# A change to a kernel

A Trainium2 kernel in raw Bass. Each change is traced through the code before it is run; then its result is given, and at the end why.

## The inputs

From the reference program:

~~~python
kernel_name = 'mk_gnn_resnorm_d4_gnn_r32_4dd994'
~~~

The reference program's inputs, by name, type and shape:

~~~text
x: float32 [3125, 64]
src: int32 [103125]
dst: int32 [103125]
edge_attr_3: float32 [103125, 3]
edge_attr_64: float32 [103125, 64]
L0_gnn_W: float32 [64, 128]
L0_gnn_attn_l: float32 [2, 64]
L0_gnn_attn_r: float32 [2, 64]
L0_gnn_bn_gamma: float32 [64]
L0_gnn_bn_beta: float32 [64]
L1_gnn_W_fc: float32 [256, 64]
L1_gnn_mu: float32 [4, 3]
L1_gnn_inv_sigma: float32 [4, 3]
L1_gnn_bias: float32 [64]
L3_gnn_W: float32 [64, 64]
L3_gnn_att_src: float32 [64]
L3_gnn_att_dst: float32 [64]
L3_gnn_bias: float32 [64]
~~~

## The kernel

This version passes the check below. Parts that the changes do not touch are left out, as marked.

~~~python
from contextlib import ExitStack
import concourse.bass as bass
from concourse import mybir
F32 = mybir.dt.float32
I32 = mybir.dt.int32
I16 = mybir.dt.int16
BF16 = mybir.dt.bfloat16
ALU = mybir.AluOpType
ACT = mybir.ActivationFunctionType
AX = mybir.AxisListType.X
N = 3125
E = 103125
D = 64
P = 128
J = 810
EP = P * J
NP = 125
NK = N // NP
G = 18
U = 5
NG = J // G
IT = NG // U
BIG = 1e37
EPS = 1e-5
SLOPE = 0.2
ROWW = [132, 256, 64, 66]
UNITS = [2, 4, 1, 1]
CORRW = [132, 64, 64, 66]
CH = [65, 64, 64, 65]
CHUNKS = [(0, 6), (6, 13), (13, 19), (19, 25)]
C = [0, 2, 4, 4]
GP = [G - c for c in C]
AHEAD = [0, 1, 1, 2]
LOTS = 5
LB = NK // LOTS
DVE_LOTS = [0, 3, 4, 4]
DRING = 5
class Step:
    def __init__(self, eng, sem):
        self.eng, self.sem, self.total, self.local, self.it, self.per = eng, sem, 0, 0, None, 0
    def link(self, ins):
        ins.then_inc(self.sem, 1)
        self.local += 1
        if self.it is None:
            self.total, self.local = self.total + 1, 0
            self.eng.wait_ge(self.sem, self.total)
        else:
            self.eng.wait_ge(self.sem, self.it * self.per + (self.total + self.local))
    def enter(self, it, per):
        self.it, self.per, self.local = it, per, 0
    def leave(self, iterations):
        assert self.local == self.per, (self.local, self.per)
        self.total += iterations * self.per
        self.it, self.local = None, 0
def gnn(nc, x, src, src_t, dst, attr3, attr64, w0, attn_l, attn_r, gamma, beta,
        w1, mu, inv_sigma, bias1, w3, att_src, att_dst, bias3, out):
    with ExitStack() as ctx:
        def sb(name, shape, dt=F32):
            return ctx.enter_context(nc.sbuf_tensor(name, shape, dt))
        def dram(name, shape, dt=F32):
            return nc.dram_tensor(name, shape, dt, kind="Internal").ap()
        def sem(name):
            return ctx.enter_context(nc.semaphore(name))
# ... lines 64 to 70 left out
        ring = ring_big[:, 0:U * G * 65].rearrange("p (s j f) -> p s j f", s=U, j=G)
# ... lines 72 to 74 left out
        wz = sb("wz", [P, 4, 65 * (G + 1)])
# ... lines 76 to 81 left out
        dec = dec_run[:, 0:2, :]
# ... lines 83 to 85 left out
        RROW = 2 * G * 132
# ... lines 87 to 89 left out
        def hot(l, i):
            n = LB * C[l] * P // 2
            if l == 1:
                space, o = (before_loops, i * n) if i < 3 else (rows_big, 2 * G * 256 + (i - 3) * n)
            else:
                space, o = rows_big, 2400 + i * n
            return space[0:NP, o:o + n].bitcast(BF16).rearrange("p (b e) -> p b e", b=LB)
        ends = rows_big[0:NP, 0:NK * 256]
        er_mx = sb("er_mx", [P, 2 * J + 2 * (J + 1)])
# ... lines 99 to 103 left out
        keep = sb("keep", [P, J])
        gauss = sb("gauss", [P, 4, J])
        dot = sb("dot", [P, 2, G])
        def spare(l):
            return er_mx[0:NP, :] if l == 1 else gauss[0:NP, :, :].rearrange("p k j -> p (k j)")
        def split(l):
            return spare(l)[:, 0:NK * 96].bitcast(BF16).rearrange("p (k t f) -> p k t f", k=NK, t=3)
        def srow16(l, slot):
            n = C[l] * 65
            o = slot % U % 3 * n
            return xw[:, :, :].rearrange("p k f -> p (k f)")[:, o:o + n].bitcast(I16).rearrange("p (c e) -> p c e", c=C[l])[:, :, 0:P]
        def srow32(l):
            if l == 1:
                return spare(1)[:, NK * 96:NK * 96 + C[1] * P].bitcast(I32)
            return er[0:NP, 1, 0:C[l] * P].bitcast(I32)
        logit = sb("logit", [P, 2, G])
        wexp_in = sb("wexp_in", [P, U, 2, 2, G])
        wexp = sb("wexp", [P, U, 2, 2, G])
        idx = sb("idx", [P, U, G], I32)
        dst_i = sb("dst_i", [P, J + 1], I32)
# ... lines 124 to 163 left out
        att3 = sb("att3", [D, 2])
        vecs = sb("vecs", [P, 6, D])
        feat_b = sb("feat_b", [NP, 4, D])
        mu_b = sb("mu_b", [P, 12])
        inv_b = sb("inv_b", [P, 12])
        mi_b = sb("mi_b", [P, 12])
        carry_t = sb("carry_t", [P, 4, P + 1])
        mc = sb("mc", [P, 2, P + 1])
        cexp_in = sb("cexp_in", [P, 2, 2, P])
        cexp = sb("cexp", [P, 2, 2, P])
        tail_s = sb("tail_s", [P, 2, P])
        carry = sb("carry", [P, 256])
        st = sb("st", [NP, 12, NK])
        bn = sb("bn", [NP, 3, D])
        parts = prod_tail[0:NP, :].rearrange("p (c f) -> p c f", f=D)
        eps = sb("eps", [P, 1])
        zero = sb("zero", [P, 1])
        nexp_in = sb("nexp_in", [NP, 3, 2, NK])
        nexp = sb("nexp", [NP, 3, 2, NK])
        loop_logit = sb("loop_logit", [NP, NK])
        pt = [ctx.enter_context(nc.psum_tensor(f"pt{i}", [P, 512], F32)) for i in range(2)]
        pa = [ctx.enter_context(nc.psum_tensor(f"pa{i}", [P, 512], F32)) for i in range(4)]
        pb = [ctx.enter_context(nc.psum_tensor(f"pb{i}", [P, 512], F32)) for i in range(2)]
        dve_step = sem("dve_step")
        preset, dst_loaded, w_loaded, x_loaded, attr3_loaded = (sem(n) for n in (
            "preset", "dst_loaded", "w_loaded", "x_loaded", "attr3_loaded"))
        iota_done, total_ready, ident_ready = sem("iota_done"), sem("total_ready"), sem("ident_ready")
        dstf_ready, dst_stored, cross_ready = sem("dstf_ready"), sem("dst_stored"), sem("cross_ready")
        drow = [sem(f"drow{i}") for i in range(DRING)]
        drow_used, starts_ready, starts_stored, next_loaded, put_ready = (sem(n) for n in (
            "drow_used", "starts_ready", "starts_stored", "next_loaded", "put_ready"))
        zero_ready, zeroed, diag_ready, rows_bcast = (sem(n) for n in (
            "zero_ready", "zeroed", "diag_ready", "rows_bcast"))
        wt_psum, wt_copied, att_ready, vec_psum, vec_ready = (sem(n) for n in (
            "wt_psum", "wt_copied", "att_ready", "vec_psum", "vec_ready"))
        gauss_in, gauss_sq, gauss_sum, gauss_ready = (sem(n) for n in (
            "gauss_in", "gauss_sq", "gauss_sum", "gauss_ready"))
        ern_ready, ern_stored, er_first_in, er_put, er_loaded = (sem(n) for n in (
            "ern_ready", "ern_stored", "er_first_in", "er_put", "er_loaded"))
        x_ready, x_stored, sel_ready, negc_psum = (sem(n) for n in (
            "x_ready", "x_stored", "sel_ready", "negc_psum"))
# ... lines 205 to 209 left out
        w_ready = {l: sem(f"w_ready{l}") for l in (0, 3)}
        dec_ready = [sem(f"dec_ready{l}") for l in range(4)]
        scanned = [sem(f"scanned{l}") for l in range(4)]
        rows_copied = [sem(f"rows_copied{l}") for l in range(4)]
        row_free = [[sem(f"row_free{l}_{r}") for r in range(2)] for l in range(4)]
        tail_ready, tails_t, exp_in, exp_ready, carry_scanned, carry_back, carry_ready = (sem(n) for n in (
            "tail_ready", "tails_t", "exp_in", "exp_ready", "carry_scanned", "carry_back", "carry_ready"))
        corr_psum, corr_copied = sem("corr_psum"), sem("corr_copied")
        ends_in = [sem(f"ends_in{c}") for c in range(len(CHUNKS))]
        proj_read = sem("proj_read")
        agg_ready, agg_t, agg_tc, proj_done, stat_ready, stat_sum, sqrt_in, sqrt_out = (sem(n) for n in (
            "agg_ready", "agg_t", "agg_tc", "proj_done", "stat_ready", "stat_sum", "sqrt_in", "sqrt_out"))
        out_stored = sem("out_stored")
        split_ready = {l: sem(f"split_ready{l}") for l in (1, 2, 3)}
        srow_loaded = {l: sem(f"srow_loaded{l}") for l in (1, 2, 3)}
        srow_ready = {l: sem(f"srow_ready{l}") for l in (1, 2, 3)}
        hot_ready = {l: sem(f"hot_ready{l}") for l in (1, 2, 3)}
        hot_diff = {l: sem(f"hot_diff{l}") for l in (1, 2, 3)}
        hot_made = {l: sem(f"hot_made{l}") for l in (1, 2, 3)}
        hot_used = {l: sem(f"hot_used{l}") for l in (1, 2, 3)}
        filled = {l: sem(f"filled{l}") for l in (1, 2, 3)}
        assert NG == U * IT and J == G * NG
        def wz3(k, ch=65):
            return wz[:, k, :].rearrange("p (f j) -> p f j", f=65)[:, 0:ch, :]
        def dec3(k, ch=65):
            return dec[:, k, :].rearrange("p (f j) -> p f j", f=65)[:, 0:ch, :]
        def run3(k, ch=65):
            return run[:, k, :].rearrange("p (f j) -> p f j", f=65)[:, 0:ch, :]
        def row_slot(l, r):
            w = ROWW[l]
            return rows_big[:, r * G * w:(r + 1) * G * w].rearrange("p (j c) -> p j c", c=w)
        def run_store(l, g):
            return run_tab[l][0:EP, :].rearrange("(p j) c -> p j c", j=J)[:, bass.ds(g * G, G), :]
        def bank_blocks(l):
            per = 512 // CORRW[l]
            return [(b, min(b + per, NK)) for b in range(0, NK, per)]
        def chunk_of(k):
            return next(c for c, (b0, b1) in enumerate(CHUNKS) if b0 <= k < b1)
        ROUNDS = [sum(len(bank_blocks(m)) for m in range(l)) for l in range(5)]
        NPROJ = [1, 2, 0, 1]
        PROJ_READS = [0, len(CHUNKS), 2 * len(CHUNKS), 2 * len(CHUNKS)]
        SOFT = (0, 3)
        BATCHES, BATCH0 = [], []
        for l in range(4):
# ... lines 254 to 261 left out
        COPIES = [2, 1, 1, 2]
        CREDIT = [4, 2, 1, 2]
        ROW_USES = [(0, 3), (0, 2), (1, 3), (1, 2), (2, 3)]
        def fetch_bank(c):
            return (pa + pb)[c]
        def rows_in(l):
            return 16 * (IT * sum(GP[:l]) + GP[l])
        def agg_of(l):
            if l == 1:
                return ends[:, :].rearrange("p (k c) -> p k c", k=NK)
            w = 128 if l == 0 else 64
            return wz[0:NP, :, :].rearrange("p a c -> p (a c)")[:, 0:NK * w].rearrange("p (k c) -> p k c", k=NK)
        block = ctx.enter_context(nc.Block())
        @block.sync
        def _(sp):
            def load_indices(l, g, s):
                sp.wait_ge(slot_free[l], g + 1)
                sp.dma_start(idx[:, s, :], src.rearrange("(p j) -> p j", j=J)[:, bass.ds(g * G, G)]
                             ).then_inc(idx_loaded[s], 16)
                if l == 0:
                    sp.dma_start(bond[:, s, :],
                                 attr64.rearrange("(p j) f -> p (j f)", j=J)[:, bass.ds(g * (G * D), G * D)]
                                 ).then_inc(bond_loaded[s], 16)
            dst2 = dst.rearrange("(p j) -> p j", j=J)
# ... lines 286 to 318 left out
            def store_er():
                sp.dma_start(er_tab.rearrange("(p k) h -> p k h", k=NK), er_n[:, :, :]).then_inc(ern_stored, 16)
            def load_er(n):
                sp.wait_ge(er_put, 16 * NK * n)
                sp.dma_start(er_raw, er_edges[0:EP, :].rearrange("(p j) h -> p j h", j=J)).then_inc(er_loaded, 16)
# ... lines 324 to 361 left out
        def _(pool):
# ... lines 363 to 369 left out
            def fetch_dst_rows():
                pool.wait_ge(dst_stored, 16)
                pool.wait_ge(cross_ready, 1)
                for k in range(NK):
                    if k >= DRING:
                        pool.wait_ge(drow_used, k - DRING + 1)
                    nc.gpsimd.indirect_dma_start(
                        drows[:, k % DRING, :], None, dst_rows,
                        bass.IndirectOffsetOnAxis(ap=bound_i[:, k:k + 1], axis=0)).then_inc(drow[k % DRING], 16)
            def gather_group(l, loads, s):
                pool.wait_ge(idx_loaded[s], loads + 16 * IT * l)
                nc.gpsimd.nop(nofuse=True)
                for j in range(GP[l]):
                    nc.gpsimd.indirect_dma_start(
                        ring[:, s, j, 0:D], None, x_tab[l],
                        bass.IndirectOffsetOnAxis(ap=idx[:, s, j:j + 1], axis=0)).then_inc(gathered[s], 16)
            def scatter_er(n):
                pool.wait_ge(ern_stored, 16 * n)
                if n == 1:
                    pool.wait_ge(put_ready, 1)
                    pool.wait_ge(zeroed, 80)
                for k in range(NK):
                    nc.gpsimd.indirect_dma_start(
                        er_edges, bass.IndirectOffsetOnAxis(ap=put_i[:, k:k + 1], axis=0),
                        er_n[:, k, :], None).then_inc(er_put, 16)
                nc.gpsimd.indirect_dma_start(
                    er_first[:, :], None, er_tab,
                    bass.IndirectOffsetOnAxis(ap=dst_i[:, 1:2], axis=0)).then_inc(er_first_in, 16)
            for l in range(4):
                if l > 0:
                    pool.wait_ge(x_stored, 16 * l)
                if l in SOFT:
                    gather_group(l, 16, 0)
                    if l == 0:
# ... lines 404 to 406 left out
                    for s in range(2 if l == 0 else 1, U):
                        gather_group(l, 16, s)
                with nc.gpsimd.Fori(1 if l in SOFT else 0, IT) as it:
                    for s in range(U):
                        gather_group(l, it * 16 + 16, s)
                pool.wait_ge(row_free[l][0], 16 * (3 * IT + 1))
                pool.wait_ge(row_free[l][1], 16 * (2 * IT + 1))
                for k in range(NK):
                    nc.gpsimd.indirect_dma_start(
                        ends[:, k * ROWW[l]:(k + 1) * ROWW[l]], None, run_tab[l],
                        bass.IndirectOffsetOnAxis(ap=end_i[:, k:k + 1], axis=0)).then_inc(ends_in[chunk_of(k)], 16)
        @block.scalar
        def _(act):
            act.wait_ge(w_loaded, 16 * 15)
            nc.scalar.mul(wst0h[:, :], wst0[:, :], 0.5).then_inc(wt_copied, 1)
            act.wait_ge(wt_psum, 1)
            nc.scalar.copy(w0t[:, :], pb[0][:, 0:D]).then_inc(wt_copied, 1)
            nc.scalar.copy(w3t[:, :], pb[0][0:D, D:2 * D]).then_inc(wt_copied, 1)
            nc.scalar.copy(wst1[:, :, :], pb[0][:, 2 * D:4 * D].rearrange("p (a o) -> p a o", a=2)
                           ).then_inc(wt_copied, 1)
            nc.scalar.copy(w1t[:, :, :], pb[0][0:D, 4 * D:8 * D].rearrange("p (k o) -> p k o", k=4)).then_inc(wt_copied, 1)
            act.wait_ge(vec_psum, 1)
            nc.scalar.copy(vecs[:, :, :], pb[1][:, 0:6 * D].rearrange("p (v f) -> p v f", v=6)).then_inc(vec_ready, 1)
            act.wait_ge(gauss_in, 1)
            act.wait_ge(attr3_loaded, 16)
            for k in range(4):
                if k >= 2:
                    act.wait_ge(gauss_sum, k - 1)
                for d in range(3):
                    nc.scalar.activation(squares[:, k % 2, d, :], pseudo[:, :, d], ACT.Square,
                                         bias=mi_b[:, 3 * k + d:3 * k + d + 1],
                                         scale=inv_b[:, 3 * k + d:3 * k + d + 1]).then_inc(gauss_sq, 1)
            act.wait_ge(gauss_sum, 4)
            nc.scalar.activation(gauss[:, :, :], gauss[:, :, :], ACT.Exp, scale=-0.5).then_inc(gauss_ready, 1)
            def decays(l, g, s):
                act.wait_ge(scanned[l], g * UNITS[l] + 1)
                if l in SOFT:
                    for h in range(UNITS[l]):
                        nc.scalar.copy(dec3(h)[:, :, 1:G + 1],
                                       wexp[:, s, 1, h:h + 1, :].broadcast_to([P, 65, G])).then_inc(dec_ready[l], 1)
                else:
                    flag = keep if l == 1 else neg
                    nc.scalar.copy(dec3(s % 2, D)[:, :, 1:G + 1],
                                   flag[:, bass.ds(g * G, G)].rearrange("p (a j) -> p a j", a=1)
                                   .broadcast_to([P, D, G])).then_inc(dec_ready[l], 1)
            def store_rows(l, g, it, s):
                before, per = ROW_USES[s]
                units, ch, stride = UNITS[l], CH[l], ROWW[l] // UNITS[l]
                slot = row_slot(l, s % 2)
                act.wait_ge(row_free[l][s % 2], it * (16 * per) + 16 * (before + 1))
                for k in range(units):
                    act.wait_ge(scanned[l], g * units + (k + 2))
                    nc.scalar.copy(slot[:, :, k * stride:k * stride + ch],
                                   run3(k % 2, ch)[:, :, 1:G + 1].rearrange("p f j -> p j f")
                                   ).then_inc(rows_copied[l], 1)
                    if l in SOFT:
                        nc.scalar.copy(slot[:, :, k * stride + 65:k * stride + 66],
                                       mxv[:, k, bass.ds(g * G + 1, G)].rearrange("p (j a) -> p j a", a=1)
                                       ).then_inc(rows_copied[l], 1)
                act.wait_ge(rows_copied[l], g * (units * COPIES[l]) + (units * COPIES[l] + CREDIT[l]))
                act.dma_start(run_store(l, g), slot).then_inc(row_free[l][s % 2], 16)
            def load_srow(l, n):
                act.dma_start(srow32(l), src_t[bass.ds(n * G + GP[l], C[l]), :].rearrange("c e -> (c e)")
                              .partition_broadcast(NP)).then_inc(srow_loaded[l], 16)
            def convert_srow(l, n, slot):
                act.wait_ge(srow_loaded[l], n * 16 + 16)
                act.wait_ge(hot_ready[l], n * DVE_LOTS[l] + DVE_LOTS[l])
                nc.scalar.copy(srow16(l, slot), srow32(l).rearrange("p (c e) -> p c e", c=C[l])
                               ).then_inc(srow_ready[l], 1)
                act.wait_ge(srow_ready[l], n + 1)
                if not isinstance(n, int) or n + 1 < NG:
                    load_srow(l, n + 1)
            def hot_lots(l, n, slot):
                for i in range(DVE_LOTS[l], LOTS):
                    act.wait_ge(hot_used[l], n * LOTS + (i + 1))
                    for b in range(LB):
                        k = i * LB + b
                        nc.scalar.activation(hot(l, i)[:, b, :].rearrange("p (c e) -> p c e", c=C[l]),
                                             srow16(l, slot), ACT.Abs, bias=nid[:, k:k + 1],
                                             scale=-1.0).then_inc(hot_diff[l], 1)
                    done = (LOTS - DVE_LOTS[l]) * LB
                    act.wait_ge(hot_diff[l], n * done + (i - DVE_LOTS[l] + 1) * LB)
                    nc.scalar.activation(hot(l, i), hot(l, i), ACT.Relu, bias=ones[0:NP, 0:1],
                                         scale=-1.0).then_inc(hot_made[l], 1)
            rounds = exps = roots = batch = 0
            def node_exp(t, shape_in):
                act.wait_ge(exp_in, exps + 1)
                nc.scalar.activation(t, shape_in, ACT.Exp).then_inc(exp_ready, 1)
            def node_sqrt(t, sums=None, scale=1.0 / D, bias=eps):
                act.wait_ge(sqrt_in, roots + 1)
                nc.scalar.activation(t, t if sums is None else sums, ACT.Sqrt, scale=scale,
                                     bias=bias[0:NP, :]).then_inc(sqrt_out, 1)
            for l in range(4):
                units = UNITS[l]
                nc.scalar.sem_inc(row_free[l][0], 16)
                nc.scalar.sem_inc(row_free[l][1], 16)
                nc.scalar.sem_inc(rows_copied[l], CREDIT[l])
                ahead = AHEAD[l]
                if ahead:
                    nc.scalar.sem_inc(hot_ready[l], 2 * DVE_LOTS[l])
                    load_srow(l, 0)
                    act.wait_ge(split_ready[l], 1)
                    for n in range(ahead + 1):
                        convert_srow(l, n, n)
                        hot_lots(l, n, n)
                def act_group(it, s):
                    g = it * U + s
                    more = ahead and (not isinstance(g, int) or g + ahead + 1 < NG)
                    if more:
                        convert_srow(l, g + (ahead + 1), s + ahead + 1)
                    if l in SOFT:
                        act.wait_ge(logits_ready[l], g + 1)
                        nc.scalar.activation(wexp[:, s, :, 0:units, :], wexp_in[:, s, :, 0:units, :],
                                             ACT.Exp).then_inc(w_ready[l], 1)
                        act.wait_ge(w_ready[l], g + 1)
                    if l in SOFT:
                        decays(l, g, s)
                    if l == 2:
                        act.wait_ge(gathered[s], it * (16 * GP[l]) + rows_in(l))
                        act.wait_ge(filled[2], g + 2)
                        nc.scalar.copy(wz3(s % 2, D)[:, :, 1:G + 1],
                                       ring[:, s, :, 0:D].rearrange("p j f -> p f j")).then_inc(slot_free[2], 1)
                    store_rows(l, g, it, s)
                    if l not in SOFT and (not isinstance(g, int) or g + 1 < NG):
                        decays(l, g + 1, (s + 1) % U)
                    if more:
                        hot_lots(l, g + (ahead + 1), s + ahead + 1)
                if l not in SOFT:
                    decays(l, 0, 0)
                with nc.scalar.Fori(0, IT - 1) as it:
                    for s in range(U):
                        act_group(it, s)
                for s in range(U):
                    act_group(IT - 1, s)
                if l in SOFT:
                    node_exp(cexp[:, :, 0:units, :], cexp_in[:, :, 0:units, :])
                    exps += 1
                act.wait_ge(carry_back, l + 1)
                width = CORRW[l]
                nc.scalar.copy(carry[:, 0:width], pb[1][:, 0:width]).then_inc(carry_ready, 1)
                for b0, b1 in bank_blocks(l):
                    act.wait_ge(corr_psum, rounds + 1)
                    nc.scalar.copy(corr[:, b0 * width:b1 * width],
                                   pa[rounds % 4][0:NP, 0:(b1 - b0) * width]).then_inc(corr_copied, 1)
                    rounds += 1
                width = 64 if l == 3 else 128
                for b0, b1 in CHUNKS:
                    if l in SOFT:
                        parts = 2 if l == 0 else 3
                        node_exp(nexp[:, 0:parts, 0:units, b0:b1], nexp_in[:, 0:parts, 0:units, b0:b1])
                        exps += 1
                    for lot in BATCHES[l][chunk_of(b0)][0]:
                        act.wait_ge(agg_t, batch + 1)
                        if batch >= 2:
                            act.wait_ge(proj_done, batch - 1)
                        nc.scalar.copy(proj_t[0:width, batch % 2, 0:len(lot) * NP],
                                       pt[batch % 2][0:width, 0:len(lot) * NP]).then_inc(agg_tc, 1)
                        batch += 1
                    if l in (1, 3) and b0:
# ... lines 566 to 574 left out
                if l == 0:
                    node_sqrt(norm[:, :], scale=1.0, bias=zero)
                    roots += 1
                    act.wait_ge(stat_sum, 2)
                    node_sqrt(bn[:, 2, :], pb[0][0:NP, 0:D], 1.0 / N)
                    roots += 1
                    node_sqrt(st[:, 1, :])
                    roots += 1
        @block.tensor
        def _(pe):
            pe.wait_ge(diag_ready, 1)
            nc.tensor.matmul(pa[0][:, 0:256], ones[:, :], diag[:, 0:2, :].rearrange("p a b -> p (a b)"),
                             start=True, stop=True).then_inc(rows_bcast, 1)
            pe.wait_ge(w_loaded, 16 * 15)
            nc.tensor.transpose(pb[0][:, 0:D], w03[:, 0:128], ident[0:D, 0:D])
            nc.tensor.transpose(pb[0][0:D, D:2 * D], w03[:, 128:192], ident[0:D, 0:D])
            for a in range(2):
                last = nc.tensor.transpose(pb[0][:, (2 + a) * D:(3 + a) * D], w1a[:, a * 128:(a + 1) * 128],
                                           ident[0:D, 0:D])
            for k in range(4):
                last = nc.tensor.transpose(pb[0][0:D, (4 + k) * D:(5 + k) * D], w1a[:, k * D:(k + 1) * D], ident[0:D, 0:D])
            last.then_inc(wt_psum, 1)
            pe.wait_ge(wt_copied, 5)
            pe.wait_ge(att_ready, 1)
            for v in range(4):
                nc.tensor.matmul(pb[1][:, v * D:(v + 1) * D], attb[:, v, :], w0t[:, :], start=True, stop=True)
            for v in range(4, 6):
                last = nc.tensor.matmul(pb[1][:, v * D:(v + 1) * D], attb[0:D, v, :], w3t[:, :], start=True, stop=True)
            last.then_inc(vec_psum, 1)
            pe.wait_ge(sel_ready, 1)
            for b in range(NK):
                last = nc.tensor.matmul(pt[1][0:NP, b:b + 1], sel[:, b::NK], ones[:, 0:1], start=True, stop=True)
            last.then_inc(negc_psum, 1)
            rounds = 0
            for l in range(4):
                units, ch, w = UNITS[l], CH[l], CORRW[l]
                stride = ROWW[l] // units
                if AHEAD[l]:
# ... lines 613 to 669 left out
                def arrived(c):
                    if l == 1:
                        b0, b1 = CHUNKS[c]
                        pe.wait_ge(ends_in[c], 16 * 2 * (b1 - b0))
                    else:
                        pe.wait_ge(agg_ready, (0 if l == 0 else len(CHUNKS)) + c + 1)
                def turn(n, lot):
                    if n >= 2:
                        pe.wait_ge(agg_tc, n - 1)
                    for i, (b, c) in enumerate(lot):
                        last = nc.tensor.transpose(pt[n % 2][0:width, i * NP:(i + 1) * NP],
                                                   agg[:, b, c * 128:c * 128 + width], ident[0:NP, 0:NP])
                    last.then_inc(agg_t, 1)
# ... lines 683 to 707 left out
        def _(dve):
# ... lines 709 to 730 left out
            CONT, SINGLE, NEXT, PASS, STOP, TAKE = range(6)
            def fl(i):
                return flags[:, i:i + 1]
# ... lines 734 to 748 left out
            link(v.tensor_copy(last_row[:, :], pa[0][:, 0:P]))
            less = wz[0:NP, :, :].rearrange("p a c -> p (a c)")[:, 0:NK * P].rearrange("p (k b) -> p k b", k=NK)
            dve.wait_ge(iota_done, 3)
            link(v.tensor_tensor(less, last_row[0:NP, :].rearrange("p (a b) -> p a b", a=1).broadcast_to([NP, NK, P]),
                                 nid[:, :].rearrange("p (k a) -> p k a", a=1).broadcast_to([NP, NK, P]), ALU.is_lt))
            link(v.tensor_reduce(cross[:, :], less, AX, ALU.add))
            link(v.tensor_scalar(cross[:, :], cross[:, :], float(P - 1), None, ALU.min))
# ... lines 756 to 768 left out
            def node_dot(dst_ap, vec):
                link(v.tensor_tensor(xt[:, :, :], xs[:, :, :], vec.rearrange("p (a f) -> p a f", a=1)
                                     .broadcast_to([NP, NK, D]), ALU.mult))
                link(v.tensor_reduce(dst_ap, xt[:, :, :], AX, ALU.add))
            dve.wait_ge(vec_ready, 1)
            dve.wait_ge(x_loaded, 16)
            node_dot(er_n[:, :, 0], vecs[0:NP, 2, :])
            node_dot(er_n[:, :, 1], vecs[0:NP, 3, :])
            v.sem_inc(ern_ready, 1)
            for k in range(NK):
# ... lines 779 to 791 left out
            link(v.tensor_scalar(has[:, :], deg, 1.0, None, ALU.min))
            link(v.tensor_scalar(nege[:, :], has[:, :], -1.0, BIG, ALU.add, ALU.mult))
            link(v.tensor_tensor(t1, t1, has[:, :], ALU.mult))
            link(v.tensor_scalar(t1, t1, float(EP), None, ALU.add))
# ... lines 796 to 802 left out
            for k in range(4):
                dve.wait_ge(gauss_sq, 3 * (k + 1))
                link(v.tensor_tensor(gauss[:, k, :], squares[:, k % 2, 0, :], squares[:, k % 2, 1, :], ALU.add))
                link(v.tensor_tensor(gauss[:, k, :], gauss[:, k, :], squares[:, k % 2, 2, :], ALU.add))
                v.sem_inc(gauss_sum, 1)
            def expand_er(n, heads):
                dve.wait_ge(er_loaded, 16 * n)
                dve.wait_ge(er_first_in, 16 * n)
                for h in range(heads):
                    last_scan = v.tensor_tensor_scan(er[:, h, :], keep[:, :], er_raw[:, :, h], er_first[:, h:h + 1],
                                                     ALU.mult, ALU.add)
                link(last_scan)
                link(v.memset(mxv[:, :, 0:1], -BIG))
            def split_features(l, t):
                link(v.tensor_copy(split(l)[:, :, 0, :], t))
                link(v.tensor_tensor(xw[:, :, :], t, split(l)[:, :, 0, :], ALU.subtract))
                link(v.tensor_copy(split(l)[:, :, 1, :], xw[:, :, :]))
                link(v.tensor_tensor(xw[:, :, :], xw[:, :, :], split(l)[:, :, 1, :], ALU.subtract))
                link(v.tensor_copy(split(l)[:, :, 2, :], xw[:, :, :]))
                v.sem_inc(split_ready[l], 1)
                v.sem_inc(hot_used[l], LOTS)
                v.sem_inc(filled[l], 1)
            def make_hot(l, g, slot):
                if isinstance(g, int) and g >= NG:
                    return
                dve.wait_ge(srow_ready[l], g + 1)
                for i in range(DVE_LOTS[l]):
                    dve.wait_ge(hot_used[l], g * LOTS + (i + 1))
                    for b in range(LB):
                        k = i * LB + b
                        last_hot = v.tensor_scalar(hot(l, i)[:, b, :].rearrange("p (c e) -> p c e", c=C[l]),
                                                   srow16(l, slot), nid[:, k:k + 1], None, ALU.is_equal)
                    last_hot.then_inc(hot_ready[l], 1)
            def fill(l, g, slot):
                if isinstance(g, int) and g >= NG:
                    return
                slot = slot % U
                dve.wait_ge(hot_used[l], g * LOTS + 2 * LOTS)
                dve.wait_ge(slot_free[l], g + 1)
                for c in range(C[l]):
                    ins = v.tensor_reduce(ring[:, slot, GP[l] + c, 0:D],
                                          fetch_bank(c)[:, 0:3 * D].rearrange("p (t f) -> p f t", t=3),
                                          AX, ALU.add)
                ins.then_inc(filled[l], 1)
            def prepare(l):
                op_max = l == 2
                for k in range(4):
                    v.memset(wz3(k)[:, :, 0:1], -BIG if op_max else 0.0)
                for k in range(2):
                    ins = v.memset(dec3(k)[:, :, 0:1], -BIG if op_max else 0.0)
                link(ins)
                v.sem_inc(scanned[l], 1)
            def logits(l, g, it, s):
                heads = UNITS[l]
                vec0 = 0 if l == 0 else 4
                dve.wait_ge(gathered[s], it * (16 * GP[l]) + rows_in(l))
                if l == 3:
                    dve.wait_ge(filled[l], g + 2)
                if l == 0:
                    dve.wait_ge(bond_loaded[s], it * 16 + 16)
                    link(v.tensor_tensor(ring[:, s, :, 0:D], ring[:, s, :, 0:D],
                                         bond[:, s, :].rearrange("p (j f) -> p j f", j=G), ALU.add))
                for h in range(heads):
                    ins = v.tensor_tensor(prod[:, h, :, :], ring[:, s, :, 0:D],
                                          vecs[:, vec0 + h:vec0 + h + 1, :].broadcast_to([P, G, D]), ALU.mult)
                link(ins)
                link(v.tensor_reduce(dot[:, 0:heads, :], prod[:, 0:heads, :, :], AX, ALU.add))
                link(v.tensor_tensor(dot[:, 0:heads, :], dot[:, 0:heads, :], er[:, 0:heads, bass.ds(g * G, G)], ALU.add))
                link(v.scalar_tensor_tensor(logit[:, 0:heads, :], dot[:, 0:heads, :], SLOPE, dot[:, 0:heads, :],
                                            ALU.mult, ALU.max))
                for h in range(heads):
                    ins = v.tensor_tensor_scan(mxv[:, h, bass.ds(g * G + 1, G)], neg[:, bass.ds(g * G, G)],
                                               logit[:, h, :], mxv[:, h, bass.ds(g * G, 1)], ALU.add, ALU.max)
                link(ins)
                now, before = mxv[:, 0:heads, bass.ds(g * G + 1, G)], mxv[:, 0:heads, bass.ds(g * G, G)]
                link(v.tensor_tensor(wexp_in[:, s, 1, 0:heads, :], before,
                                     neg[:, bass.ds(g * G, G)].rearrange("p (a j) -> p a j", a=1)
                                     .broadcast_to([P, heads, G]), ALU.add))
                v.tensor_tensor(wexp_in[:, s, 0, 0:heads, :], logit[:, 0:heads, :], now, ALU.subtract)
                v.tensor_tensor(wexp_in[:, s, 1, 0:heads, :], wexp_in[:, s, 1, 0:heads, :], now,
                                ALU.subtract).then_inc(logits_ready[l], 1)
            def scans(l, g, s):
                units, ch = UNITS[l], CH[l]
                if l in SOFT:
                    dve.wait_ge(w_ready[l], g + 1)
                if l != 2:
                    for k in range(units):
                        weight = wexp[:, s, 0, k:k + 1, :] if l in SOFT else gauss[:, k:k + 1, bass.ds(g * G, G)]
                        ins = v.tensor_tensor(wz3(k, ch)[:, :, 1:G + 1], ring[:, s, :, 0:ch].rearrange("p j f -> p f j"),
                                              weight.broadcast_to([P, ch, G]), ALU.mult)
                    link(ins)
                    v.sem_inc(slot_free[l], 1)
                else:
                    dve.wait_ge(slot_free[2], g + (U + 1))
                def keep_last(k):
                    to = wz3((s + 1) % U % 2 if l == 2 else k, ch)
                    dve.wait_ge(scanned[l], g * units + (k + 2))
                    return v.tensor_copy(to[:, :, 0:1], run3(k % 2, ch)[:, :, G:G + 1])
                for k in range(units):
                    if l in SOFT or k == 0:
                        dve.wait_ge(dec_ready[l], g * (units if l in SOFT else 1) + ((k if l in SOFT else 0) + 1))
                    dve.wait_ge(rows_copied[l], g * (units * COPIES[l]) + (k * COPIES[l] + 1))
                    d = dec[:, k if l in SOFT else s % 2, 0:ch * (G + 1)]
                    z = wz[:, s % 2 if l == 2 else k, 0:ch * (G + 1)]
                    ops = (ALU.add, ALU.max) if l == 2 else (ALU.mult, ALU.add)
                    v.tensor_tensor_scan(run[:, k % 2, 0:ch * (G + 1)], d, z, 0.0, *ops).then_inc(scanned[l], 1)
                    if 0 < k < units - 1:
                        link(keep_last(k - 1))
                    elif k > 0:
                        keep_last(k - 1)
                link(keep_last(units - 1))
            def loop_soft(l):
                a, f = (7, 2) if l == 0 else (6, 2)
                def group(it, s):
                    g = it * U + s
                    nxt = it + 1 if s == U - 1 else it
                    if l == 3:
                        fill(l, g + 1, s + 1)
                        make_hot(l, g + 2, s + 2)
                    if not isinstance(g, int) or g + 1 < NG:
                        logits(l, g + 1, nxt, (s + 1) % U)
                    scans(l, g, s)
                if l == 3:
                    make_hot(l, 0, 0)
                    fill(l, 0, 0)
                    make_hot(l, 1, 1)
                    expand_er(2, 1)
                logits(l, 0, 0, 0)
                with nc.vector.Fori(0, IT - 1) as it:
                    step.enter(it, U * (a + f))
                    for s in range(U):
                        group(it, s)
                step.leave(IT - 1)
                for s in range(U):
                    group(IT - 1, s)
            def loop_plain(l):
                def group(it, s):
                    g = it * U + s
                    fill(l, g, s)
                    make_hot(l, g + 1, s + 1)
                    if l == 1:
                        dve.wait_ge(gathered[s], it * (16 * GP[l]) + rows_in(l))
                        dve.wait_ge(filled[1], g + 2)
                    scans(l, g, s)
                make_hot(l, 0, 0)
                with nc.vector.Fori(0, IT - 1) as it:
                    step.enter(it, U * (1 if l == 2 else 4))
                    for s in range(U):
                        group(it, s)
                step.leave(IT - 1)
                for s in range(U):
                    group(IT - 1, s)
            n_exp = n_root = 0
            def carries(l):
                nonlocal n_exp
                units, ch = UNITS[l], CH[l]
                if l in SOFT:
                    for h in range(units):
                        ins = v.tensor_scalar(diag[:, h, :], ident[:, :], mxv[:, h, J:J + 1], None, ALU.mult)
                    link(ins)
                v.sem_inc(tail_ready, 1)
                dve.wait_ge(tails_t, l + 1)
                tails = pb[0]
                if l in SOFT:
                    mrow = pt[0][:, 0:units * P].rearrange("p (h b) -> p h b", h=units)
                    for h in range(units):
                        ins = v.tensor_tensor_scan(mc[:, h, 1:P + 1], negpass_b[:, :], mrow[:, h, :], -BIG,
                                                   ALU.add, ALU.max)
                    link(ins)
                    v.tensor_tensor(cexp_in[:, 1, 0:units, :], mrow, mc[:, 0:units, 1:P + 1], ALU.subtract)
                    link(v.tensor_tensor(cexp_in[:, 0, 0:units, :], mc[:, 0:units, 0:P],
                                         negpass_b[:, :].rearrange("p (a b) -> p a b", a=1)
                                         .broadcast_to([P, units, P]), ALU.add))
                    v.tensor_tensor(cexp_in[:, 0, 0:units, :], cexp_in[:, 0, 0:units, :], mc[:, 0:units, 1:P + 1],
                                    ALU.subtract).then_inc(exp_in, 1)
                    n_exp += 1
                    dve.wait_ge(exp_ready, n_exp)
                    for h in range(units):
                        ins = v.tensor_tensor(tail_s[0:ch, h, :], tails[0:ch, h * P:(h + 1) * P], cexp[0:ch, 1, h, :],
                                              ALU.mult)
                    link(ins)
                    for h in range(units):
                        ins = v.tensor_tensor_scan(carry_t[0:ch, h, 1:P + 1], cexp[0:ch, 0, h, :], tail_s[0:ch, h, :],
                                                   0.0, ALU.mult, ALU.add)
                else:
                    for k in range(units):
                        ins = v.tensor_tensor_scan(
                            carry_t[0:ch, k, 1:P + 1], (negpass_b if l == 2 else pass_b)[0:ch, :],
                            tails[0:ch, k * P:(k + 1) * P], -BIG if l == 2 else 0.0,
                            *((ALU.add, ALU.max) if l == 2 else (ALU.mult, ALU.add)))
                ins.then_inc(carry_scanned, 1)
            def bk(ap, n):
                return ap.rearrange("p (k a) -> p k a", a=1).broadcast_to([NP, ap.shape[1], n])
            def bf(ap, n=NK):
                return ap.rearrange("p (a f) -> p a f", a=1).broadcast_to([NP, n, D])
            def merge_soft(l, b0, b1):
                nonlocal n_exp
                heads, nk = UNITS[l], b1 - b0
                e4 = ends[:, b0 * ROWW[l]:b1 * ROWW[l]].rearrange("p (k h c) -> p k h c", k=nk, h=heads)
                c4 = corr[:, b0 * ROWW[l]:b1 * ROWW[l]].rearrange("p (k h c) -> p k h c", k=nk, h=heads)
# ... lines 1003 to 1010 left out
                def both(ap):
                    return ap[:, b0:b1].rearrange("p (a k) -> p a k", a=1).broadcast_to([NP, heads, nk])
                s0, s1 = x0[:, 0:heads, :], x1[:, 0:heads, :]
                m_all, den = m_all[:, 0:heads, :], den[:, 0:heads, :]
# ... lines 1015 to 1038 left out
                for h in range(heads):
                    to = agg[:, :, h * D:(h + 1) * D]
                    v.tensor_tensor(to, e4[:, :, h, 0:D], bk(f0[:, h, :], D), ALU.mult)
                    link(v.tensor_tensor(c4[:, :, h, 0:D], c4[:, :, h, 0:D], bk(f1[:, h, :], D), ALU.mult))
                    ins = v.tensor_tensor(to, to, c4[:, :, h, 0:D], ALU.add)
                    if l == 3:
                        link(ins)
                        link(v.tensor_tensor(xt[:, b0:b1, :], xs[:, b0:b1, :], bk(f2[:, h, :], D), ALU.mult))
                        ins = v.tensor_tensor(to, to, xt[:, b0:b1, :], ALU.add)
                link(ins)
                v.sem_inc(agg_ready, 1)
            def root(t):
                nonlocal n_root
                v.sem_inc(sqrt_in, 1)
                n_root += 1
                dve.wait_ge(sqrt_out, n_root)
                link(v.reciprocal(t, t))
            def free_slots(l):
                if l == 3:
                    link(v.memset(ring[:, :, :, D:D + 1], 1.0))
                v.sem_inc(slot_free[l], U)
            def projected(l, b0, b1):
                dve.wait_ge(proj_done, BATCHES[l][chunk_of(b0)][1])
                p = pa[chunk_of(b0)][0:NP, 0:(b1 - b0) * D].rearrange("p (k f) -> p k f", f=D)
                w = xw[:, b0:b1, :]
                if l == 0:
                    ins = v.tensor_copy(w, p)
                else:
                    ins = v.tensor_tensor(w, w, p, ALU.add)
                link(ins)
                v.sem_inc(proj_read, 1)
# ... lines 1070 to 1089 left out
            def part_sum(c):
                b0, b1 = CHUNKS[c]
                projected(0, b0, b1)
                link(v.tensor_reduce(parts[:, c, :], xw[:, b0:b1, :].rearrange(by_f), AX, ALU.add))
                v.sem_inc(stat_ready, 1)
# ... lines 1095 to 1171 left out
_INS = ["x", "src", "src_t", "dst", "edge_attr_3", "edge_attr_64", "L0_gnn_W", "L0_gnn_attn_l", "L0_gnn_attn_r",
        "L0_gnn_bn_gamma", "L0_gnn_bn_beta", "L1_gnn_W_fc", "L1_gnn_mu", "L1_gnn_inv_sigma", "L1_gnn_bias",
        "L3_gnn_W", "L3_gnn_att_src", "L3_gnn_att_dst", "L3_gnn_bias"]
def kernel(**inputs):
# ... lines 1176 to 1180 left out
    for name in _INS:
# ... lines 1182 to 1189 left out
        args.append(nc.dram_tensor(f"in_{name}", a.shape, mybir.dt.from_np(a.dtype), kind="ExternalInput").ap())
    args.append(nc.dram_tensor("out_0", (N, D), F32, kind="ExternalOutput").ap())
# ... lines 1192 to 1194 left out
~~~

## The check

Each version is built for the chip and then run in the instruction-level simulator with its race detector on. The run must end, and the outputs must be finite and agree with the reference within bounds. A version can fail by a data race, a semaphore race, a deadlock, NaN or inf, wrong values, a read of memory that it has not written, or a refusal by the build. The simulator fills memory that was never written with NaN and refuses most reads of bytes that still belong to an earlier tile. The race detector takes semaphore waits and drains, with what follows from them, as order. Queue order serves between TensorE's matmuls and transposes, except in the row-tile case below; on another engine it does not order a compute instruction's write after an earlier compute instruction's read, whatever the distance. It also counts as data races, when nothing orders them, two engines on one PSUM bank and 32-partition quadrant, reads included; two matmuls from different row tiles of one tiling mode into one bank and quadrant; and two Pool instructions in which different Q7 cores both read or both write the same 16 partitions, the cores being counted from each operand's start partition. A wait on an engine's compute instruction covers its earlier compute instructions. Most reads of SBUF or PSUM bytes last written under another tensor's name are refused, padding included.

## Change 1, to the kernel above

~~~diff
--- before.py
+++ after.py
@@ -181,9 +181,11 @@
         nexp_in = sb("nexp_in", [NP, 3, 2, NK])
         nexp = sb("nexp", [NP, 3, 2, NK])
         loop_logit = sb("loop_logit", [NP, NK])
-        pt = [ctx.enter_context(nc.psum_tensor(f"pt{i}", [P, 512], F32)) for i in range(2)]
-        pa = [ctx.enter_context(nc.psum_tensor(f"pa{i}", [P, 512], F32)) for i in range(4)]
-        pb = [ctx.enter_context(nc.psum_tensor(f"pb{i}", [P, 512], F32)) for i in range(2)]
+        ps = ctx.enter_context(nc.psum_tensor("ps", [P, 8 * 512], F32))
+        pt, pa, pb = ([ps[:, i * 512:(i + 1) * 512] for i in of] for of in ((0, 1), (2, 3, 4, 5), (6, 7)))
+        wexp_p = ps[:, 0:U * 4 * G].rearrange("p (s e h j) -> p s e h j", s=U, e=2, h=2)
+        dec_p = ps[:, 2 * 512:2 * 512 + 2 * 65 * (G + 1)].rearrange("p (k c) -> p k c", k=2)
+        vecs_p = pb[1][:, 0:6 * D].rearrange("p (v f) -> p v f", v=6)
         dve_step = sem("dve_step")
         preset, dst_loaded, w_loaded, x_loaded, attr3_loaded = (sem(n) for n in (
             "preset", "dst_loaded", "w_loaded", "x_loaded", "attr3_loaded"))
@@ -231,8 +233,14 @@
         assert NG == U * IT and J == G * NG
         def wz3(k, ch=65):
             return wz[:, k, :].rearrange("p (f j) -> p f j", f=65)[:, 0:ch, :]
-        def dec3(k, ch=65):
-            return dec[:, k, :].rearrange("p (f j) -> p f j", f=65)[:, 0:ch, :]
+        def dec_of(l):
+            return dec_p if l == 0 else dec
+        def wexp_of(l):
+            return wexp_p if l == 0 else wexp
+        def vecs_of(l):
+            return vecs_p if l == 0 else vecs
+        def dec3(l, k, ch=65):
+            return dec_of(l)[:, k, :].rearrange("p (f j) -> p f j", f=65)[:, 0:ch, :]
         def run3(k, ch=65):
             return run[:, k, :].rearrange("p (f j) -> p f j", f=65)[:, 0:ch, :]
         def row_slot(l, r):
@@ -442,11 +450,11 @@
                 act.wait_ge(scanned[l], g * UNITS[l] + 1)
                 if l in SOFT:
                     for h in range(UNITS[l]):
-                        nc.scalar.copy(dec3(h)[:, :, 1:G + 1],
-                                       wexp[:, s, 1, h:h + 1, :].broadcast_to([P, 65, G])).then_inc(dec_ready[l], 1)
+                        nc.scalar.copy(dec3(l, h)[:, :, 1:G + 1],
+                                       wexp_of(l)[:, s, 1, h:h + 1, :].broadcast_to([P, 65, G])).then_inc(dec_ready[l], 1)
                 else:
                     flag = keep if l == 1 else neg
-                    nc.scalar.copy(dec3(s % 2, D)[:, :, 1:G + 1],
+                    nc.scalar.copy(dec3(l, s % 2, D)[:, :, 1:G + 1],
                                    flag[:, bass.ds(g * G, G)].rearrange("p (a j) -> p a j", a=1)
                                    .broadcast_to([P, D, G])).then_inc(dec_ready[l], 1)
             def store_rows(l, g, it, s):
@@ -516,7 +524,7 @@
                         convert_srow(l, g + (ahead + 1), s + ahead + 1)
                     if l in SOFT:
                         act.wait_ge(logits_ready[l], g + 1)
-                        nc.scalar.activation(wexp[:, s, :, 0:units, :], wexp_in[:, s, :, 0:units, :],
+                        nc.scalar.activation(wexp_of(l)[:, s, :, 0:units, :], wexp_in[:, s, :, 0:units, :],
                                              ACT.Exp).then_inc(w_ready[l], 1)
                         act.wait_ge(w_ready[l], g + 1)
                     if l in SOFT:
@@ -849,7 +857,7 @@
                 for k in range(4):
                     v.memset(wz3(k)[:, :, 0:1], -BIG if op_max else 0.0)
                 for k in range(2):
-                    ins = v.memset(dec3(k)[:, :, 0:1], -BIG if op_max else 0.0)
+                    ins = v.memset(dec3(l, k)[:, :, 0:1], -BIG if op_max else 0.0)
                 link(ins)
                 v.sem_inc(scanned[l], 1)
             def logits(l, g, it, s):
@@ -864,7 +872,7 @@
                                          bond[:, s, :].rearrange("p (j f) -> p j f", j=G), ALU.add))
                 for h in range(heads):
                     ins = v.tensor_tensor(prod[:, h, :, :], ring[:, s, :, 0:D],
-                                          vecs[:, vec0 + h:vec0 + h + 1, :].broadcast_to([P, G, D]), ALU.mult)
+                                          vecs_of(l)[:, vec0 + h:vec0 + h + 1, :].broadcast_to([P, G, D]), ALU.mult)
                 link(ins)
                 link(v.tensor_reduce(dot[:, 0:heads, :], prod[:, 0:heads, :, :], AX, ALU.add))
                 link(v.tensor_tensor(dot[:, 0:heads, :], dot[:, 0:heads, :], er[:, 0:heads, bass.ds(g * G, G)], ALU.add))
@@ -887,7 +895,7 @@
                     dve.wait_ge(w_ready[l], g + 1)
                 if l != 2:
                     for k in range(units):
-                        weight = wexp[:, s, 0, k:k + 1, :] if l in SOFT else gauss[:, k:k + 1, bass.ds(g * G, G)]
+                        weight = wexp_of(l)[:, s, 0, k:k + 1, :] if l in SOFT else gauss[:, k:k + 1, bass.ds(g * G, G)]
                         ins = v.tensor_tensor(wz3(k, ch)[:, :, 1:G + 1], ring[:, s, :, 0:ch].rearrange("p j f -> p f j"),
                                               weight.broadcast_to([P, ch, G]), ALU.mult)
                     link(ins)
@@ -902,7 +910,7 @@
                     if l in SOFT or k == 0:
                         dve.wait_ge(dec_ready[l], g * (units if l in SOFT else 1) + ((k if l in SOFT else 0) + 1))
                     dve.wait_ge(rows_copied[l], g * (units * COPIES[l]) + (k * COPIES[l] + 1))
-                    d = dec[:, k if l in SOFT else s % 2, 0:ch * (G + 1)]
+                    d = dec_of(l)[:, k if l in SOFT else s % 2, 0:ch * (G + 1)]
                     z = wz[:, s % 2 if l == 2 else k, 0:ch * (G + 1)]
                     ops = (ALU.add, ALU.max) if l == 2 else (ALU.mult, ALU.add)
                     v.tensor_tensor_scan(run[:, k % 2, 0:ch * (G + 1)], d, z, 0.0, *ops).then_inc(scanned[l], 1)
~~~

### Trace

1. Hunks in order.
 - Eight PSUM tensors `pt0..1`, `pa0..3`, `pb0..1` become one tensor `ps`, [128, 4096] fp32. `pt, pa, pb` become column slices of it: pt = banks 0-1, pa = 2-5, pb = 6-7. Three new views appear: `wexp_p` (columns 0 on), `dec_p` (columns 1024 on) and `vecs_p` (bank 7).
 - `dec_of`, `wexp_of`, `vecs_of` are added. They give the PSUM view for l == 0 and the SBUF tensor otherwise. `dec3` gains an `l` argument.
 - `decays` (ACT): the copy reads `wexp_of(l)` and writes `dec3(l, ...)`.
 - `act_group` (ACT): the Exp writes `wexp_of(l)`.
 - `prepare` (DVE): memset of column 0 of `dec3(l, k)`.
 - `logits` (DVE): the multiply reads `vecs_of(l)`.
 - `scans` (DVE): the weight comes from `wexp_of(l)`.
 - `scans` (DVE): the scan operand `d` comes from `dec_of(l)`.
 - No semaphore, wait or increment changes in any hunk.

2. Space and bank layout. 8 * 512 * 4 = 16384 bytes per partition, which is exactly the whole of PSUM, as before.
 - `wexp_p`: U*4*G = 5*4*18 = 360 columns, bank 0 only.
 - `dec_p`: 2*65*19 = 2470 columns, 1024 to 3494. Half k=0 is 1024..2258 and half k=1 is 2259..3493.
 - Bank 4 is columns 2048..2559, so half 0 covers banks 2, 3 and part of 4, and half 1 covers the rest of 4, bank 5 and part of 6.
 - `vecs_p`: 384 columns of bank 7.
 The views do not overlap each other. Both halves of `dec_p` do meet in bank 4.

3. Are the operands legal? The weight multiply has `ring` (SBUF) and `wexp_p` (PSUM). The scan has `d` (PSUM) and `z` (SBUF). The logits multiply has `ring` and `vecs_p`. Each has one tensor input in PSUM, and the Trainium skill allows a VectorE instruction at most one. ACT copying PSUM to PSUM in fp32 is a 4-byte write. GpSimd touches none of the views. Matmul outputs still use slices of 512 columns starting on bank boundaries, so each stays in one bank. An engine operand that spans several banks within a partition is one address run, and the skill says trn2 can read several banks with one instruction. Nothing printed refuses these operands.

4. Who writes `vecs_p` before layer 0 reads it? PE writes `pb[1][:, 0:6*D]` and increments `vec_psum`; ACT copies it to `vecs` and increments `vec_ready`; DVE has `dve.wait_ge(vec_ready, 1)` before `node_dot`, ahead of `logits(0, ...)`. The ACT read of bank 7 is therefore complete and the data is there. The next printed user of `pb[1]` is the `carry_back` path after the layer-0 loop. PE lines between are left out.

5. Layer 0, bank 0, Exp write against DVE. `act_group` waits `logits_ready[0] >= g + 1` and writes `wexp_p[:, s]`. For g = 1 the write could meet DVE's read of group 0's weights in the same bank. DVE issues `logits(1)` first, then `scans(0)`, so `logits_ready = 2` alone does not order it. However ACT runs `store_rows(0, 0, 0, 0)` before group 1, and it holds `act.wait_ge(scanned[l], g * units + (k + 2))`: for k = 0, `scanned >= 2`, that is prepare's 1 plus the first scan of group 0. That scan comes after the weight multiplies, which were linked with a DVE wait. The Exp of group 1 is ordered after those reads.

6. Layer 0, bank 0, ACT read against DVE read. Is anything between `decays` and the weight multiply? After the Exp of group g, ACT waits `w_ready[l], g + 1` and enters `decays`, whose only wait is `act.wait_ge(scanned[l], g * UNITS[l] + 1)`.
 - First trip, g = 0: it needs `scanned >= 1`, given by prepare. ACT then reads `wexp_p[:, 0, 1, 0:1, :]` in bank 0, and again for h = 1.
 - DVE in `scans(0, 0, 0)`: `dve.wait_ge(w_ready[l], g + 1)`, the same increment, then for k = 0, 1 the multiply reads `wexp_p[:, 0, 0, k:k+1, :]`, bank 0, all four quadrants.
 Both start from `w_ready >= 1`. DVE waits on `dec_ready` only after the multiplies, in the later `for k` loop. ACT does not wait on `slot_free` or `dve_step` here. So neither is ordered after the other.
 - A middle trip, g = 7 (it = 1, s = 2): ACT needs `scanned >= 15`, which is all 14 scans of groups 0-6 plus 1. DVE needs `w_ready >= 8`. Nothing in group 7's scans has run, so the pair is again free.
 - The last, g = 44: `scanned >= 89`, `w_ready >= 45`, the same.
 In SBUF two reads did no harm; in PSUM, the Trainium skill's PSUM page says ScalarE-read with VectorE-read on one bank and quadrant raises the collision, disjoint columns included. This is a finding.

7. Layer 0, bank 4, ACT write against DVE read. `decays` issues the copies for h = 0 and h = 1 back to back, each incrementing `dec_ready`. DVE's first scan waits `dec_ready[l], g * 2 + 1`, so only the h = 0 copy, and `rows_copied[l] >= g * 4 + 1`.
 - g = 0: `rows_copied` starts with CREDIT 4, so it passes at once.
 - g = 7: 29 is needed; the credit covers 4, so 25 real copies, the first copy of group 6, which ACT issued before `decays(7)`.
 Neither wait covers the h = 1 copy. The k = 0 scan reads 1024..2258, so bank 4 columns 2048..2258, while ACT writes 2259 on in bank 4 for h = 1. No wait of ACT holds that copy for the scan. This is a second unordered pair in one bank and all quadrants, a write against a read.

8. Other places.
 - `keep_last` and the scan of k = 1 wait for `dec_ready` g*2+2, and the next group's `decays` waits for all of this group's scans. These are ordered.
 - Prepare's memset of `dec3(0, k)` lies in banks 2, 4; its call site is left out, so its order with earlier `pa` traffic cannot be judged.
 - `carries` reading `pt[0]` and `pb[0]` follows `tail_ready` and `tails_t`; the PE side is left out.
 - No `step` count changes, since no `link` was added. No wait was added either, so no new deadlock appears.
 - Values would be the same if no collision is modelled, as the columns are disjoint.

9. Weighing. The layout is within space, operands look legal, and first writes precede first reads. Two bank conflicts in layer 0 follow from printed lines: ACT's decay reads against DVE's weight reads in bank 0 (step 6), and ACT's second decay copy against DVE's first scan in bank 4 (step 7). Both recur in every group and are unordered on every schedule; step 6 is met first, in group 0. The detector should report a data race between ACT and DVE on a PSUM bank. A remaining doubt is a build refusal of some PSUM operand form, which no printed line supports.

Verdict before the run: it fails with a data race (chance of passing: 4 in 100).

### Result

The version failed with a data race.

~~~text
PsumBankConflict: PSUM bank conflict (core 0): DVE READ(ps) and the earlier Activation READ(ps) both use PSUM bank 0, partitions 0-31, and nothing orders them: the earlier instruction is Activation instruction #22 and engine DVE is only synchronized with Activation instructions through #20.
Prior Instruction I-2503 : ACT TensorCopy out=[dt.float32@ps_set+2260:[[4096, 128], [19, 65], [1, 18]]] in=[dt.float32@ps_set+54:[[4096, 128], [0, 65], [1, 18]]]  update:S[dec_ready0]++1
Current Instruction I-6887 : DVE TensorTensor wait:S[w_ready0]>=R[DVE_tmp_6834] out=[dt.float32@wz_set+1:[[4940, 128], [19, 65], [1, 18]]] in=[dt.float32@ring_big_set:[[8154, 128], [1, 65], [65, 18]], dt.float32@ps_set:[[4096, 128], [0, 65], [1, 18]]] op=AluOpType.mult 
~~~

## Trying a fix

Step 6 found this: ACT instruction #22, reading `ps_set+54`, is the h = 1 copy of `decays` (36 + 18 columns), and DVE's I-6887 reads `ps_set+0` for k = 0, both in bank 0 after `w_ready0`. A wait for both copies before the weight multiplies supplies the order and also closes step 7's bank 4 pair.

~~~diff
--- before.py
+++ after.py
@@ -894,4 +894,6 @@
                 if l in SOFT:
                     dve.wait_ge(w_ready[l], g + 1)
+                if l == 0:
+                    dve.wait_ge(dec_ready[l], g * units + units)
                 if l != 2:
                     for k in range(units):
~~~

At `dec_ready[0] >= 2g + 2` both ACT copies are complete, so their reads of bank 0 and the write of bank 4 precede DVE's multiplies and scans. No cycle arises: `decays` needs only `scanned[0] >= 2g + 1`, given by the earlier group, and `logits` for the group is already issued. No `link` is added, so step counts hold. The remaining risk is a bank conflict or overwrite in left-out setup or PE lines, which the first fault could hide. Chance of passing: 86 in 100.

The patched version passed the check.

The pass confirms that one wait orders ACT's two decay reads before DVE's weight multiplies. It cures the fault, though the patched version was not run on a chip. The bank 4 pair never failed alone, so its part is not proven. The patch gives up the overlap of the decay copies with the multiplies and the k = 0 scan. "given by the earlier group" is false for group 0, where `prepare` gives it.

## Why change 1 failed

The rule comes from the Trainium skill's PSUM page and is applied by the check: two engines on one PSUM bank and quadrant at once collide, reads included.

In the kernel before the change `wexp` was SBUF, where a read by ACT and a read by DVE are harmless to each other, so it needed no wait on `dec_ready` before the multiplies.

A run on a chip would go wrong if the reads overlap: the skill reports ScalarE-read with VectorE-read raising the collision and mostly returning wrong data.

The trace in hindsight. The forecast before the run was right, and step 6 decided it: same bank, same pair of reads, group 0.

Step 7 is false in "ACT writes 2259 on": the copy starts at 2260, as the message shows; 2259 belongs to the memset. Its conflict in bank 4 stands on the printed waits, but no run reported it. The patched version orders that pair too, since DVE waits for both decay copies before its first scan.

Step 8 is false in "lies in banks 2, 4": the memsets step 19 columns over 65 features, 1024 to 2240 and 2259 to 3475, so banks 2 to 6. Its doubt about order rested on left-out lines; the patched version keeps those memsets in PSUM and passed. Steps 4 and 8 also left PE lines open, and the same pass reported nothing against them.

To carry over. When a buffer moves from SBUF to PSUM, list for each bank and quadrant it occupies every pair of accesses by two different engines, whatever columns they touch and reads against reads included, and find the waits that order each pair.
